# Rotary cross-attention and top-32 gene feed-forward over sixteen 128-row tiles

A Trainium2 kernel in raw Bass, and a series of changes to it. Each change is traced through the code, then its result is given.

The kernel gives each engine its own program: setup code, then (on all but sync) `begin()`, then a software pipeline whose `iteration(l, a, b, c, d)` works on up to five tiles at different stages. Sync and scalar DMAs bring in inputs and weights, the tensor engine transposes and multiplies into PSUM buffers such as `dense`, `score_b` and `gene`, and the scalar and vector engines split fp32 operands into high and low parts for `three_pass`. Pool applies the rotary products and adds the bias and the last residual. `stage_a` and `stage_b` first hold raw weights and are later reused as `probs`, `qk_sb`, `qk_cos`, `qk_sin`, `logit` and others. All order between engines comes from explicit semaphores, most of them raised once per tile and waited on at `t + 1`.

## The inputs

The reference program's inputs, by name, type and shape:

~~~text
x: float32 [16, 128, 512]
ctx_1024: float32 [16, 128, 256]
fside_BxSx2_0: float32 [16, 128, 2]
L0_xattn_Wq: float32 [512, 512]
L0_xattn_Wkv: float32 [256, 1024]
L0_xattn_Wout: float32 [512, 512]
L0_xattn_bout: float32 [512]
L0_ffn_Wc: float32 [1024, 512]
L0_ffn_temperature: float32 []
L0_ffn_genes: float32 [1024, 64]
L0_ffn_Wd: float32 [512, 64]
L0_ffn_Wu: float32 [512, 64]
L0_ffn_norm_w: float32 [512]
L0_ffn_scale: float32 []
~~~

## The kernel

This version passes the check below. Parts that the changes do not touch are left out, as marked.

~~~python
from contextlib import ExitStack
import concourse.bass as bass
from concourse import mybir
P = 128
TILES = 16
DIM, CTX = 512, 256
HEADS, HD = 32, 16
GENES, GD = 1024, 64
TOP = 32
XK, CK, GK = DIM // P, CTX // P, GENES // P
XSLOTS = 6
GROUPS = 4
GH = HEADS // GROUPS
LN_EPS = 1e-5
RMS_EPS = 2.0 ** -23
UNIT = 2048.0
REMOVED = -3.0e38
ROPE_FREQS = [10000.0 ** (-j / 4) for j in range(4)]
TWO_PI_HI, TWO_PI_LO = 6.28125, 6.283185307179586 - 6.28125
f32, f32r = mybir.dt.float32, mybir.dt.float32r
f16, i32 = mybir.dt.float16, mybir.dt.int32
ALU = mybir.AluOpType
ACT = mybir.ActivationFunctionType
def build(nc, x, ctx, pos, wq, wkv, wout, bout, wc, temp, genes, wd, wu, norm_w, scale, out):
    stack = ExitStack()
    with stack:
        def sb(name, shape, dt=f32):
            return stack.enter_context(nc.sbuf_tensor(name, shape, dt))
        def ps(name):
            return stack.enter_context(nc.psum_tensor(name, [P, 1024], f32))
        def sem(name):
            return stack.enter_context(nc.semaphore(name))
        wq_h, wq_l = sb("wq_h", [P, XK, DIM], f32r), sb("wq_l", [P, XK, DIM], f32r)
        wkv_h, wkv_l = sb("wkv_h", [P, CK, 2 * DIM], f32r), sb("wkv_l", [P, CK, 2 * DIM], f32r)
        wout_h, wout_l = sb("wout_h", [P, XK, DIM], f32r), sb("wout_l", [P, XK, DIM], f32r)
        wcT_h, wcT_l = sb("wcT_h", [P, XK, GENES], f32r), sb("wcT_l", [P, XK, GENES], f32r)
        wduT_h, wduT_l = sb("wduT_h", [2 * GD, 2 * DIM], f32r), sb("wduT_l", [GD, 2 * DIM], f32r)
        genes_sb = sb("genes_sb", [P, GK, 2 * GD])
        du_raw = sb("du_raw", [P, 2, XK, 2 * GD])
        bout_sb = sb("bout_sb", [P, DIM])
        norm_sb = sb("norm_sb", [P, XK])
        wc_scale = sb("wc_scale", [P, XK])
        up_scale = sb("up_scale", [P, XK])
        knob = sb("knob", [P, 4])
        minus_half = sb("minus_half", [P, 1])
        ident = sb("ident", [P, P])
        ident16 = sb("ident16", [P, P], f16)
        pos_raw = sb("pos_raw", [TILES, 2 * P])
        cos_t, sin_t = sb("cos_t", [P, TILES * 8]), sb("sin_t", [P, TILES * 8])
        stage_a = sb("stage_a", [P, 4096])
        stage_b = sb("stage_b", [P, 6144])
        wc_raw = stage_a[:, :].rearrange("p (g d) -> p g d", d=DIM)
        wq_raw = stage_b[:, 0:2048]
        wkv_raw = stage_b[:, 2048:4096]
        wout_raw = stage_b[:, 4096:6144]
        probs = [stage_a[:, 0:1024], stage_a[:, 1024:2048]]
        gene_w = stage_a[:, 2048:3072]
        gene_wT = stage_a[:, 3072:4096]
        qk_sb = stage_b[:, 0:1024]
        qk_cos, qk_sin = stage_b[:, 1024:2048], stage_b[:, 2048:3072]
        logit = stage_b[:, 3072:4096]
        rest = stage_b[:, 4096:5120]
        oT_sb = stage_b[:, 5120:6144]
        x_ring = sb("x_ring", [P, XSLOTS * DIM])
        ctx_sb = sb("ctx_sb", [P, CTX])
        xn = sb("xn", [P, DIM])
        xT_h, xT_l = sb("xT_h", [P, DIM], f32r), sb("xT_l", [P, DIM], f32r)
        cT_h, cT_l = sb("cT_h", [P, CTX], f32r), sb("cT_l", [P, CTX], f32r)
        turned = sb("turned", [P, 2 * DIM])
        parts = sb("parts", [P, 2 * HEADS, 4, HD], f16)
        qT, kT = sb("qT", [P, HEADS // 2 * P], f16), sb("kT", [P, HEADS // 2 * P], f16)
        v_ext = sb("v_ext", [P, HEADS, 32])
# ... lines 73 to 149 left out
        def slot(t):
            if isinstance(t, int):
                return x_ring[:, (t % XSLOTS) * DIM:(t % XSLOTS + 1) * DIM]
            return x_ring[:, bass.ds((t % XSLOTS) * DIM, DIM)]
        def trig(table, t):
            at = table[:, t * 8:(t + 1) * 8] if isinstance(t, int) else table[:, bass.ds(t * 8, 8)]
            return at.unsqueeze(1).broadcast_to([P, 2 * HEADS, 8])
        q_parts, k_parts = parts[:, 0:HEADS], parts[:, HEADS:2 * HEADS]
        def head_major(t, n):
            return t[:, n * DIM:(n + 1) * DIM].rearrange("p (h d) -> p h d", d=HD)
        def pair_in(n, m):
            at = n * HEADS + 2 * m
            return parts[:, at:at + 2].rearrange("p h l d -> p (h l d)")
        def rows_of(t, head):
            r = 64 * (head % 2)
            return t[r:r + 64, (head // 2) * P:(head // 2 + 1) * P]
# ... lines 166 to 169 left out
        def last_tile(t):
            return isinstance(t, int) and t == TILES - 1
        def first(t):
            return isinstance(t, int) and t == 0
        def hold(eng):
            eng.wait_ge(s_trig, 1)
        def run(eng, begin, filling, iteration, draining):
            begin()
# ... lines 178 to 184 left out
        def _(sp):
# ... lines 186 to 206 left out
            load_ctx(0)
            sp.dma_start(wkv_raw, wkv.rearrange("(k p) n -> p k n", p=P)).then_inc(s_wkv, 16)
            sp.wait_ge(s_x, 16)
            load_x(1)
# ... lines 211 to 226 left out
            def next_ctx(t):
                sp.wait_ge(s_cT, t + 1)
                load_ctx(t + 1)
# ... lines 230 to 234 left out
            def iteration(l, a, b, c, d):
                if l is not None and not (isinstance(l, int) and (l == 0 or l == TILES - 1)):
                    next_x(l)
                if a is not None and not (isinstance(a, int) and a == TILES - 1):
                    next_ctx(a)
                if b is not None:
                    shift(b)
                if d is not None:
                    store(d)
# ... lines 244 to 251 left out
        def _(pool):
            pool.memset(ident[:], 0.0).then_inc(s_pool_setup, 1)
            pool.wait_ge(s_pool_setup, 1)
            pool.affine_select(out=ident[:], in_=ident[:], compare_op=ALU.not_equal, fill=1.0, base=0,
                               pattern=[[-1, P]], channel_multiplier=1).then_inc(s_ident, 1)
            pool.memset(minus_half[:], -0.5).then_inc(s_pool_setup, 1)
            pool.wait_ge(s_pool_setup, 2)
# ... lines 259 to 261 left out
            def add_bout(t):
                hold(pool)
                pool.wait_ge(s_xn, t + 1)
                pool.tensor_tensor(slot(t), slot(t), bout_sb[:], ALU.add).then_inc(s_xb, 1)
            def rope(t, n):
                def halves(m):
                    return m[:, n * DIM:(n + 1) * DIM].rearrange("p (a j) -> p a j", j=8)
                hold(pool)
                pool.wait_ge((s_q_sb, s_k_sb)[n], t + 1)
                if not first(t):
                    pool.wait_ge(s_rot[n], t)
                pool.tensor_tensor(halves(qk_cos), halves(qk_sb), trig(cos_t, t), ALU.mult).then_inc(s_cosm[n], 1)
                pool.tensor_tensor(halves(qk_sin), halves(qk_sb), trig(sin_t, t), ALU.mult).then_inc(s_sinm[n], 1)
            def rope_sum(t, n):
                c = qk_cos[:, n * DIM:(n + 1) * DIM].rearrange("p (two h j) -> p two h j", two=2, j=8)
                s = qk_sin[:, n * DIM:(n + 1) * DIM].rearrange("p (two h j) -> p two h j", two=2, j=8)
                o = turned[:, n * DIM:(n + 1) * DIM].rearrange("p (h two j) -> p h two j", two=2, j=8)
                pool.wait_ge(s_cosm[n], t + 1)
                pool.wait_ge(s_sinm[n], t + 1)
                if not first(t):
                    pool.wait_ge(s_hi[n], t)
                    pool.wait_ge(s_lo[n], t)
                pool.tensor_tensor(o[:, :, 0], c[:, 0], s[:, 1], ALU.subtract)
                pool.tensor_tensor(o[:, :, 1], c[:, 1], s[:, 0], ALU.add).then_inc(s_rot[n], 1)
            def split_lo(t, n):
                pool.wait_ge(s_rot[n], t + 1)
                pool.wait_ge(s_hi[n], t + 1)
                if not first(t):
                    pool.wait_ge(s_tr[2 * n + 1], t)
                to = (q_parts[:, :, 1], k_parts[:, :, 2])[n]
                pool.tensor_tensor(to, head_major(turned, n), (q_parts, k_parts)[n][:, :, 0],
                                   ALU.subtract).then_inc(s_lo[n], 1)
            def ln2(t):
                pool.wait_ge(s_var2, t + 1)
                if not first(t):
                    pool.wait_ge(s_normx, t)
                pool.tensor_tensor(rstd2[:], var2[:], minus_half[:], ALU.pow).then_inc(s_norm2, 1)
            def finish(t):
                hold(pool)
                pool.wait_ge(s_t2, t + 1)
                pool.tensor_tensor(slot(t), slot(t), down[:], ALU.add).then_inc(s_y, 1)
            def iteration(l, a, b, c, d):
                if a is not None:
                    add_bout(a)
                    rope(a, 1)
                    rope(a, 0)
                    rope_sum(a, 0)
                    rope_sum(a, 1)
                    split_lo(a, 0)
                    split_lo(a, 1)
                if d is not None:
                    finish(d)
                if l is not None:
                    ln1(l)
                if b is not None:
                    ln2(b)
            filling = iteration
            def draining(l, a, b, c, d):
                if a is not None:
                    rope(a, 1)
# ... lines 322 to 331 left out
            def begin():
                ln1(0)
                pool.wait_ge(s_split_kv, 1)
                rope(0, 0)
                rope_sum(0, 0)
                ln1(1)
                rope(0, 1)
                rope_sum(0, 1)
                split_lo(0, 0)
                split_lo(0, 1)
                pool.wait_ge(s_small, 16 * 4)
                add_bout(0)
            run(pool, begin, filling, iteration, draining)
        @block.scalar
        def _(act):
            act.dma_start(wq_raw, wq.rearrange("(k p) n -> p k n", p=P)).then_inc(s_wq, 16)
            act.dma_start(norm_sb[:], norm_w).then_inc(s_small, 16)
            act.dma_start(knob[:, 0:1], temp.rearrange("(o n) -> o n", o=1).broadcast_to([P, 1])).then_inc(s_small, 16)
            act.dma_start(knob[:, 1:2], scale.rearrange("(o n) -> o n", o=1).broadcast_to([P, 1])).then_inc(s_small, 16)
            act.wait_ge(s_angle, 1)
            nc.scalar.activation(sin_t[:], angle[:, 0], ACT.Sin)
            nc.scalar.activation(cos_t[:], angle[:, 1], ACT.Sin).then_inc(s_trig, 1)
            act.wait_ge(s_wq, 16)
            for k in range(XK):
                last = nc.scalar.activation(
                    wq_h[:, k].rearrange("p (two a) -> p two a", two=2),
                    wq_raw[:, k * DIM:(k + 1) * DIM].rearrange("p (a two) -> p two a", two=2),
                    ACT.Copy, scale=0.25)
            last.then_inc(s_wq_h, 1)
            def split_wkv():
                act.wait_ge(s_wkv, 16)
                for k in range(CK):
                    raw = wkv_raw[:, k * 1024:(k + 1) * 1024]
                    nc.scalar.activation(wkv_h[:, k, 0:DIM].rearrange("p (two a) -> p two a", two=2),
                                         raw[:, 0:DIM].rearrange("p (a two) -> p two a", two=2), ACT.Copy)
                    last = nc.scalar.activation(wkv_h[:, k, DIM:1024], raw[:, DIM:1024], ACT.Copy)
                last.then_inc(s_wkv_h, 1)
            def wout_hi():
                act.wait_ge(s_wout, 16)
                nc.scalar.activation(wout_h[:].rearrange("p k n -> p (k n)"), wout_raw,
                                     ACT.Copy).then_inc(s_wout_h, 1)
            def wcT_hi(k):
                act.wait_ge(s_scales, 1)
                act.wait_ge(s_wcT, k + 1)
                nc.scalar.activation(wcT_h[:, k], wcT_bank[k][:], ACT.Copy,
                                     scale=wc_scale[:, k:k + 1]).then_inc(s_wcT_h, 1)
            def duT_hi():
                act.wait_ge(s_duT, 1)
                nc.scalar.activation(wduT_h[:], score_b[:], ACT.Copy).then_inc(s_duT_h, 1)
            def ctx_hi(t):
                act.wait_ge(s_cT, t + 1)
                if not first(t):
                    act.wait_ge(s_v, t)
                nc.scalar.activation(cT_h[:], dense[:, 512:512 + CTX], ACT.Copy).then_inc(s_cT_h, 1)
            def x_hi(t):
                act.wait_ge(s_xT, t + 1)
                if not first(t):
                    act.wait_ge(s_q, t)
                nc.scalar.activation(xT_h[:], dense[:, 0:DIM], ACT.Copy).then_inc(s_xT_h, 1)
            def read_q(t):
                act.wait_ge(s_q, t + 1)
                if not first(t):
                    act.wait_ge(s_cosm[0], t)
                    act.wait_ge(s_sinm[0], t)
                nc.scalar.activation(qk_sb[:, 0:DIM], dense[:, 0:DIM], ACT.Copy).then_inc(s_q_sb, 1)
            def read_k(t):
                act.wait_ge(s_k, t + 1)
                if not first(t):
                    act.wait_ge(s_cosm[1], t)
                    act.wait_ge(s_sinm[1], t)
                nc.scalar.activation(qk_sb[:, DIM:2 * DIM], dense[:, 512:1024], ACT.Copy).then_inc(s_k_sb, 1)
            def read_v(t):
                act.wait_ge(s_v, t + 1)
                if not first(t):
                    act.wait_ge(s_av[3], t)
                nc.scalar.activation(v_ext[:, :, 0:HD], score_b[:, 0:DIM].rearrange("p (h d) -> p h d", d=HD),
                                     ACT.Copy).then_inc(s_v_sb, 1)
            def split_hi(t, n):
                act.wait_ge(s_rot[n], t + 1)
# ... lines 411 to 413 left out
                nc.scalar.activation(to, head_major(turned, n).unsqueeze(2).broadcast_to([P, HEADS, 2, HD]),
                                     ACT.Copy).then_inc(s_hi[n], 1)
            def read_qkT(t, n):
                act.wait_ge(s_tr[n], t + 1)
# ... lines 418 to 420 left out
                src = dense[:, (n % 2) * 512:(n % 2 + 1) * 512].bitcast(f16)
                nc.scalar.activation(dst, src, ACT.Copy).then_inc(s_trr[n], 1)
            def read_neg_max(t):
                act.wait_ge(s_nmT, t + 1)
                if not first(t):
                    act.wait_ge(s_shift, t * 64)
                nc.scalar.activation(neg_maxT[:], score_a[:, 0:64].bitcast(f16), ACT.Copy).then_inc(s_nmT_sb, 1)
            def exp_group(t, g):
                act.wait_ge(s_st[g], t + 1)
# ... lines 430 to 434 left out
            def read_oT(t, n):
# ... lines 436 to 438 left out
                nc.scalar.activation(oT_sb[:, n * 512:(n + 1) * 512], dense[:, n * 512:(n + 1) * 512],
                                     ACT.Copy).then_inc(s_oT[n], 1)
            def attn_hi(t):
                act.wait_ge(s_aT, t + 1)
                if not first(t):
                    act.wait_ge(s_proj, t)
                nc.scalar.activation(aT_h[:], gene[:, 0:DIM], ACT.Copy).then_inc(s_aT_h, 1)
            def y_hi(t):
                act.wait_ge(s_yT, t + 1)
                if not first(t):
                    act.wait_ge(s_lg[1], t)
                nc.scalar.activation(yT_h[:], gene[:, 0:DIM], ACT.Copy).then_inc(s_yT_h, 1)
            def read_logits(t, n):
                act.wait_ge(s_lg[n], t + 1)
# ... lines 453 to 455 left out
                nc.scalar.activation(logit[:, n * 512:(n + 1) * 512], gene[:, n * 512:(n + 1) * 512],
                                     ACT.Copy).then_inc(s_lgr[n], 1)
            def gene_exp(t):
                act.wait_ge(s_ntop, t + 1)
# ... lines 460 to 462 left out
            def read_wT(t, n):
# ... lines 464 to 466 left out
                nc.scalar.activation(gene_wT[:, n * 512:(n + 1) * 512], gene[:, n * 512:(n + 1) * 512],
                                     ACT.Copy).then_inc(s_wTr[n], 1)
            def e_hi(t):
                act.wait_ge(s_eT, t + 1)
                if not first(t):
                    act.wait_ge(s_upp, t)
                nc.scalar.activation(eT_h[:], gene[:, 0:P], ACT.Copy).then_inc(s_eT_h, 1)
            def tanh(t):
                act.wait_ge(s_dn, t + 1)
# ... lines 476 to 479 left out
            def iteration(l, a, b, c, d):
                if a is not None:
                    ctx_hi(a)
                    x_hi(a)
                if c is not None:
                    y_hi(c)
                if a is not None:
                    read_k(a)
                if b is not None:
                    read_neg_max(b)
                if c is not None:
                    read_logits(c, 0)
                    read_logits(c, 1)
                if a is not None:
                    read_q(a)
                if b is not None:
                    exp_group(b, 0)
                    exp_group(b, 1)
                if d is not None:
                    read_wT(d, 0)
                    read_wT(d, 1)
                if b is not None:
                    exp_group(b, 2)
                    read_oT(b, 0)
                    exp_group(b, 3)
                if d is not None:
                    e_hi(d)
                if a is not None:
                    split_hi(a, 0)
                if b is not None:
                    read_oT(b, 1)
                if a is not None:
                    split_hi(a, 1)
                if d is not None:
                    tanh(d)
                if a is not None:
                    read_qkT(a, 0)
                    read_qkT(a, 1)
                if b is not None:
                    attn_hi(b)
                if a is not None:
                    read_qkT(a, 2)
                if c is not None:
                    gene_exp(c)
                if a is not None:
                    read_qkT(a, 3)
                    read_v(a)
# ... lines 527 to 574 left out
            def begin():
                x_hi(0)
                ctx_hi(0)
                split_wkv()
                read_q(0)
                read_k(0)
                wout_hi()
                read_v(0)
                split_hi(0, 0)
                wcT_hi(0)
                wcT_hi(1)
                split_hi(0, 1)
                wcT_hi(2)
                wcT_hi(3)
                duT_hi()
                for n in range(4):
                    read_qkT(0, n)
            run(act, begin, filling, iteration, draining)
        @block.vector
        def _(dve):
# ... lines 595 to 607 left out
            step(nc.vector.scalar_tensor_tensor(angle[:, 0], turns, -TWO_PI_HI, angle[:, 0], ALU.mult, ALU.add))
            step(nc.vector.scalar_tensor_tensor(angle[:, 0], turns, -TWO_PI_LO, angle[:, 0], ALU.mult, ALU.add))
            step(nc.vector.tensor_scalar(angle[:, 0], angle[:, 0], 3.1415925, -3.1415925, ALU.min, ALU.max))
            step(nc.vector.tensor_scalar(angle[:, 2], angle[:, 0], -1.0, None, ALU.mult))
            step(nc.vector.tensor_tensor(angle[:, 1], angle[:, 0], angle[:, 2], ALU.max))
            nc.vector.tensor_scalar(angle[:, 1], angle[:, 1], -1.0, 1.5707963, ALU.mult, ALU.add).then_inc(s_angle, 1)
            dve.wait_ge(s_ident, 1)
            nc.vector.tensor_copy(ident16[:], ident[:])
            nc.vector.memset(v_ext[:, :, HD:32], 0.0)
# ... lines 617 to 620 left out
            def scales():
                dve.wait_ge(s_small, 16 * 4)
                step(nc.vector.tensor_scalar(knob[:, 2:3], knob[:, 0:1], 0.1, None, ALU.max))
                step(nc.vector.reciprocal(knob[:, 2:3], knob[:, 2:3]))
                nc.vector.tensor_scalar(wc_scale[:], norm_sb[:], knob[:, 2:3], None, ALU.mult).then_inc(s_scales, 1)
                step(nc.vector.tensor_scalar(up_scale[:], norm_sb[:], knob[:, 1:2], None, ALU.mult))
            def scale_up():
                dve.wait_ge(s_du, 64)
                nc.vector.tensor_tensor(du_raw[:, 1], du_raw[:, 1],
                                        up_scale[:].unsqueeze(2).broadcast_to([P, XK, 2 * GD]),
                                        ALU.mult).then_inc(s_up, 1)
            def wout_lo():
                dve.wait_ge(s_wout_h, 1)
                nc.vector.tensor_tensor(wout_l[:].rearrange("p k n -> p (k n)"), wout_raw,
                                        wout_h[:].rearrange("p k n -> p (k n)").bitcast(f32),
                                        ALU.subtract).then_inc(s_split_out, 1)
            def wcT_lo(k):
                dve.wait_ge(s_wcT_h, k + 1)
                nc.vector.scalar_tensor_tensor(wcT_l[:, k], wcT_bank[k][:], wc_scale[:, k:k + 1],
                                               wcT_h[:, k].bitcast(f32), ALU.mult,
                                               ALU.subtract).then_inc(s_split_wcT, 1)
            def duT_lo():
                dve.wait_ge(s_duT_h, 1)
                nc.vector.tensor_tensor(wduT_l[:], score_b[0:GD, :], wduT_h[0:GD].bitcast(f32),
                                        ALU.subtract).then_inc(s_split_duT, 1)
            def norm1_stats(t):
                dve.wait_ge(s_ident, 1)
                dve.wait_ge(s_x, (t + 1) * 16)
                nc.vector.bn_stats(bn1[:], slot(t)).then_inc(s_bn1, 1)
                dve.wait_ge(s_ident, 1)
                dve.wait_ge(s_bn1, t + 1)
                nc.vector.bn_aggr(mv1[:], bn1[:]).then_inc(s_mv1, 1)
                dve.wait_ge(s_mv1, t + 1)
                nc.vector.tensor_scalar(var1[:], mv1[:, 1:2], LN_EPS, None, ALU.add).then_inc(s_var1, 1)
            def norm1_apply(t):
                dve.wait_ge(s_rstd1, t + 1)
                if not first(t):
                    dve.wait_ge(s_xT, t)
                nc.vector.tensor_scalar(xn[:], slot(t), mv1[:, 0:1], rstd1[:], ALU.subtract,
                                        ALU.mult).then_inc(s_xn, 1)
            def ctx_lo(t):
                dve.wait_ge(s_cT_h, t + 1)
                nc.vector.tensor_tensor(cT_l[:], dense[:, 512:512 + CTX], cT_h[:].bitcast(f32),
                                        ALU.subtract).then_inc(s_cT_l, 1)
            def x_lo(t):
                dve.wait_ge(s_xT_h, t + 1)
                nc.vector.tensor_tensor(xT_l[:], dense[:, 0:DIM], xT_h[:].bitcast(f32),
                                        ALU.subtract).then_inc(s_xT_l, 1)
            def group_max(t, g):
                dve.wait_ge(s_sc[g], t + 1)
# ... lines 671 to 675 left out
            def negate_max(t):
# ... lines 677 to 681 left out
                if not first(t):
                    dve.wait_ge(s_nmT, t)
                nc.vector.tensor_scalar(high, maxima, -1.0 / UNIT, None, ALU.mult).then_inc(s_nmh, 1)
                dve.wait_ge(s_nmh, t + 1)
                nc.vector.scalar_tensor_tensor(low, maxima, -1.0 / UNIT, high, ALU.mult, ALU.subtract).then_inc(s_nml, 1)
            def normalise(t):
                o = score_b[:].rearrange("p (h e) -> p h e", e=32)
# ... lines 689 to 693 left out
                nc.vector.tensor_tensor(attn[:].rearrange("p (h d) -> p h d", d=HD), o[:, :, 0:HD],
                                        inv_sum[:].unsqueeze(2).broadcast_to([P, HEADS, HD]),
                                        ALU.mult).then_inc(s_attn, 1)
            def attn_lo(t):
                dve.wait_ge(s_aT_h, t + 1)
                nc.vector.tensor_tensor(aT_l[:], gene[:, 0:DIM], aT_h[:].bitcast(f32),
                                        ALU.subtract).then_inc(s_aT_l, 1)
            def residual(t):
                dve.wait_ge(s_proj, t + 1)
                dve.wait_ge(s_xb, t + 1)
                nc.vector.tensor_tensor(slot(t), gene[:, 512:1024], slot(t), ALU.add).then_inc(s_x1, 1)
            def norm2_stats(t):
                hold(dve)
                dve.wait_ge(s_x1, t + 1)
                nc.vector.bn_stats(bn2[:], slot(t)).then_inc(s_bn2, 1)
                hold(dve)
                dve.wait_ge(s_bn2, t + 1)
                nc.vector.bn_aggr(mv2[:], bn2[:]).then_inc(s_mv2, 1)
                dve.wait_ge(s_mv2, t + 1)
                nc.vector.tensor_scalar(var2[:], mv2[:, 1:2], 1.0 + RMS_EPS, RMS_EPS * LN_EPS, ALU.mult,
                                        ALU.add).then_inc(s_var2, 1)
            def norm2_apply(t):
# ... lines 716 to 718 left out
                nc.vector.tensor_scalar(yn[:], slot(t), mv2[:, 0:1], rstd2[:], ALU.subtract,
                                        ALU.mult).then_inc(s_yn, 1)
            def y_lo(t):
                dve.wait_ge(s_yT_h, t + 1)
                nc.vector.tensor_tensor(yT_l[:], gene[:, 0:DIM], yT_h[:].bitcast(f32),
                                        ALU.subtract).then_inc(s_yT_l, 1)
            def keep_norm(t):
                dve.wait_ge(s_norm2, t + 1)
# ... lines 727 to 747 left out
            def negate_top(t):
                dve.wait_ge(s_top[0], t + 1)
                if not first(t):
                    dve.wait_ge(s_gexp, t)
                nc.vector.tensor_scalar(neg_top[:], top[:, 0:1], -1.0, None, ALU.mult).then_inc(s_ntop, 1)
            def mask(t):
                dve.wait_ge(s_rem[3], t + 1)
                dve.wait_ge(s_gexp, t + 1)
                nc.vector.scalar_tensor_tensor(gene_w, rest, REMOVED, gene_w, ALU.is_equal, ALU.mult,
                                               accum_out=gene_sum[:]).then_inc(s_gw, 1)
                dve.wait_ge(s_gw, t + 1)
# ... lines 759 to 763 left out
                if not first(t):
                    dve.wait_ge(s_t2, t)
                nc.vector.tensor_tensor(up_factor[:], normx[:, 1:2], inv_gene_sum[:], ALU.mult).then_inc(s_upf, 1)
            def e_lo(t):
                dve.wait_ge(s_eT_h, t + 1)
                if not first(t):
                    dve.wait_ge(s_upp, t)
                nc.vector.tensor_copy(eT_hl[0:GD], eT_h[0:GD].bitcast(f32))
                nc.vector.tensor_tensor(eT_hl[GD:2 * GD], gene[GD:2 * GD, 0:P],
                                        eT_h[GD:2 * GD].bitcast(f32), ALU.subtract).then_inc(s_eT_l, 1)
            def combine(t):
                dve.wait_ge(s_tanh, t + 1)
                dve.wait_ge(s_normx, t + 1)
                nc.vector.scalar_tensor_tensor(down[:], slot(t), normx[:, 0:1], down[:], ALU.subtract,
                                               ALU.mult).then_inc(s_t1, 1)
                dve.wait_ge(s_t1, t + 1)
                dve.wait_ge(s_upp, t + 1)
                dve.wait_ge(s_upf, t + 1)
                nc.vector.scalar_tensor_tensor(down[:], down[:], up_factor[:], gene[:, 512:1024], ALU.mult,
                                               ALU.mult).then_inc(s_t2, 1)
            norm1_stats(0)
            norm1_apply(0)
            dve.wait_ge(s_wq_h, 1)
            for k in range(XK):
                last = nc.vector.scalar_tensor_tensor(
                    wq_l[:, k].rearrange("p (two a) -> p two a", two=2),
                    wq_raw[:, k * DIM:(k + 1) * DIM].rearrange("p (a two) -> p two a", two=2), 0.25,
                    wq_h[:, k].bitcast(f32).rearrange("p (two a) -> p two a", two=2), ALU.mult, ALU.subtract)
            last.then_inc(s_split_q, 1)
            x_lo(0)
            ctx_lo(0)
            dve.wait_ge(s_wkv_h, 1)
            for k in range(CK):
                raw = wkv_raw[:, k * 1024:(k + 1) * 1024]
                nc.vector.tensor_tensor(wkv_l[:, k, 0:DIM].rearrange("p (two a) -> p two a", two=2),
                                        raw[:, 0:DIM].rearrange("p (a two) -> p two a", two=2),
                                        wkv_h[:, k, 0:DIM].bitcast(f32).rearrange("p (two a) -> p two a", two=2),
                                        ALU.subtract)
                last = nc.vector.tensor_tensor(wkv_l[:, k, DIM:1024], raw[:, DIM:1024],
                                               wkv_h[:, k, DIM:1024].bitcast(f32), ALU.subtract)
            last.then_inc(s_split_kv, 1)
            def iteration(l, a, b, c, d):
                if b is not None:
                    group_max(b, 0)
                if c is not None:
                    norm2_apply(c)
                if a is not None:
                    ctx_lo(a)
                if b is not None:
                    group_max(b, 1)
                if c is not None:
                    y_lo(c)
                if b is not None:
                    group_max(b, 2)
                    group_max(b, 3)
                    negate_max(b)
                if d is not None:
                    mask(d)
                if a is not None:
                    x_lo(a)
                if c is not None:
                    find_top(c, 0)
                    remove_top(c, 0)
                    find_top(c, 1)
                    negate_top(c)
                if l is not None:
                    norm1_stats(l)
                if c is not None:
                    remove_top(c, 1)
                    find_top(c, 2)
                if d is not None:
                    e_lo(d)
                if c is not None:
                    remove_top(c, 2)
                    find_top(c, 3)
                if b is not None:
                    normalise(b)
                if d is not None:
                    combine(d)
                if b is not None:
                    attn_lo(b)
                if c is not None:
                    remove_top(c, 3)
                    keep_norm(c)
                if l is not None:
                    norm1_apply(l)
                if b is not None:
                    residual(b)
                    norm2_stats(b)
            filling = iteration
            def draining(l, a, b, c, d):
# ... lines 855 to 862 left out
                if a is not None:
                    x_lo(a)
                if b is not None:
                    group_max(b, 2)
# ... lines 867 to 880 left out
                if c is not None:
                    find_top(c, 2)
                    negate_top(c)
                    remove_top(c, 2)
                if b is not None:
                    normalise(b)
                if d is not None:
                    combine(d)
                if b is not None:
                    attn_lo(b)
                if c is not None:
                    find_top(c, 3)
                    keep_norm(c)
                    remove_top(c, 3)
                if b is not None:
                    residual(b)
                    norm2_stats(b)
            def begin():
                scales()
                norm1_stats(1)
                wcT_lo(0)
                scale_up()
                norm1_apply(1)
                wcT_lo(1)
                for k in range(2, 4):
                    wcT_lo(k)
                wout_lo()
                duT_lo()
            run(dve, begin, filling, iteration, draining)
        @block.tensor
        def _(pe):
            pe.wait_ge(s_ident, 1)
            pe.wait_ge(s_pos, 16)
            for c in range(2):
                last = nc.tensor.transpose(dense[:, c * TILES:(c + 1) * TILES], pos_raw[:, c:2 * P:2],
                                           ident[0:TILES, 0:TILES])
            last.then_inc(s_posT, 1)
            def wcT(k):
                pe.wait_ge(s_wc, 16)
                if k == 3:
                    pe.wait_ge(s_split_wcT, 1)
                for g in range(GK):
                    last = nc.tensor.transpose(wcT_bank[k][:, g * P:(g + 1) * P], wc_raw[:, g, k * P:(k + 1) * P], ident[:])
                last.then_inc(s_wcT, 1)
            def duT():
                pe.wait_ge(s_up, 1)
                pe.wait_ge(s_split_wcT, 2)
                for n in range(2):
                    for k in range(XK):
                        last = nc.tensor.transpose(score_b[:, n * DIM + k * P:n * DIM + (k + 1) * P],
                                                   du_raw[:, n, k], ident[:])
# ... lines 932 to 941 left out
            def columns(w, at):
                return lambda k: w[:, k, at:at + 512]
            def transpose_x(t):
                pe.wait_ge(s_xn, t + 1)
                if not first(t):
                    pe.wait_ge(s_trr[2], t)
                for k in range(XK):
                    last = nc.tensor.transpose(dense[:, k * P:(k + 1) * P], xn[:, k * P:(k + 1) * P], ident[:])
                last.then_inc(s_xT, 1)
            def transpose_ctx(t):
                pe.wait_ge(s_ctx, (t + 1) * 16)
                if not first(t):
                    pe.wait_ge(s_trr[3], t)
                for k in range(CK):
                    last = nc.tensor.transpose(dense[:, 512 + k * P:512 + (k + 1) * P],
                                               ctx_sb[:, k * P:(k + 1) * P], ident[:])
                last.then_inc(s_cT, 1)
            def project_q(t):
                pe.wait_ge(s_xT_h, t + 1)
                pe.wait_ge(s_xT_l, t + 1)
                three_pass(dense[:, 0:512], (xT_h, xT_l), (columns(wq_h, 0), columns(wq_l, 0)),
                           XK).then_inc(s_q, 1)
            def project_k(t):
                pe.wait_ge(s_cT_h, t + 1)
                pe.wait_ge(s_cT_l, t + 1)
                three_pass(dense[:, 512:1024], (cT_h, cT_l), (columns(wkv_h, 0), columns(wkv_l, 0)),
                           CK).then_inc(s_k, 1)
            def project_v(t):
                if not first(t):
                    pe.wait_ge(s_attn, t)
                three_pass(score_b[:, 0:512], (cT_h, cT_l), (columns(wkv_h, 512), columns(wkv_l, 512)),
                           CK).then_inc(s_v, 1)
            def transpose_qk(t, n):
                if n == 0:
# ... lines 976 to 1055 left out
            def project_out(t):
                pe.wait_ge(s_aT_h, t + 1)
                pe.wait_ge(s_aT_l, t + 1)
                if not isinstance(t, int) or t >= 2:
                    pe.wait_ge(s_t2, t - 1)
                three_pass(gene[:, 512:1024], (aT_h, aT_l), (columns(wout_h, 0), columns(wout_l, 0)),
                           XK).then_inc(s_proj, 1)
            def transpose_y(t):
                pe.wait_ge(s_yn, t + 1)
# ... lines 1065 to 1067 left out
            def logits(t, n):
# ... lines 1069 to 1071 left out
                three_pass(gene[:, n * 512:(n + 1) * 512], (yT_h, yT_l),
                           (columns(wcT_h, n * 512), columns(wcT_l, n * 512)), XK).then_inc(s_lg[n], 1)
            def transpose_w(t, n):
                pe.wait_ge(s_gw, t + 1)
# ... lines 1076 to 1097 left out
            def iteration(l, a, b, c, d):
                if b is not None:
                    scores(b, 0)
                    scores(b, 1)
                if a is not None:
                    transpose_ctx(a)
                    transpose_x(a)
                if b is not None:
                    scores(b, 2)
                if c is not None:
                    transpose_y(c)
                if a is not None:
                    project_k(a)
                if b is not None:
                    scores(b, 3)
                if c is not None:
                    logits(c, 0)
                if b is not None:
                    transpose_neg_max(b)
                if c is not None:
                    logits(c, 1)
                if a is not None:
                    project_q(a)
                if b is not None:
                    scoresT(b, 0)
                if d is not None:
                    transpose_w(d, 0)
                if b is not None:
                    scoresT(b, 1)
                if d is not None:
                    transpose_w(d, 1)
                if b is not None:
                    values(b, 0)
                    scoresT(b, 2)
                    values(b, 1)
                    scoresT(b, 3)
                if d is not None:
                    express(d)
                if b is not None:
                    values(b, 2)
                    values(b, 3)
                if d is not None:
                    down_up(d)
                if b is not None:
                    transpose_o(b)
                if a is not None:
                    transpose_qk(a, 0)
                    transpose_qk(a, 1)
                if b is not None:
                    transpose_attn(b)
                if a is not None:
                    transpose_qk(a, 2)
                    transpose_qk(a, 3)
                if b is not None:
                    project_out(b)
                if a is not None:
                    project_v(a)
# ... lines 1155 to 1195 left out
                    transpose_qk(a, 0)
                if b is not None:
                    values(b, 3)
                if d is not None:
                    down_up(d)
                if b is not None:
                    transpose_o(b)
                if a is not None:
                    transpose_qk(a, 1)
                    transpose_qk(a, 2)
                if b is not None:
                    transpose_attn(b)
                if a is not None:
                    project_v(a)
                    transpose_qk(a, 3)
                if b is not None:
                    project_out(b)
            def begin():
                transpose_x(0)
                transpose_ctx(0)
                pe.wait_ge(s_consts, 1)
                pe.wait_ge(s_split_q, 1)
                project_q(0)
                pe.wait_ge(s_split_kv, 1)
                project_k(0)
                project_v(0)
                wcT(0)
                pe.wait_ge(s_v_sb, 1)
                wcT(1)
                wcT(2)
                wcT(3)
                duT()
                for n in range(4):
                    transpose_qk(0, n)
                pe.wait_ge(s_genes, 32)
                pe.wait_ge(s_split_out, 1)
                pe.wait_ge(s_split_wcT, 4)
                pe.wait_ge(s_split_duT, 1)
            run(pe, begin, filling, iteration, draining)
NAMES = ['x', 'ctx_1024', 'fside_BxSx2_0', 'L0_xattn_Wq', 'L0_xattn_Wkv', 'L0_xattn_Wout', 'L0_xattn_bout',
         'L0_ffn_Wc', 'L0_ffn_temperature', 'L0_ffn_genes', 'L0_ffn_Wd', 'L0_ffn_Wu', 'L0_ffn_norm_w',
         'L0_ffn_scale']
def kernel(**inputs):
# ... lines 1239 to 1243 left out
    for name in NAMES:
        a = np.ascontiguousarray(inputs[name])
        a = a.reshape(a.shape or (1,))
        if name == 'L0_ffn_norm_w':
            a = np.ascontiguousarray(a.reshape(XK, P).T)
        arrays[name + "_dram"] = a
        args.append(nc.dram_tensor(name + "_dram", a.shape, mybir.dt.from_np(a.dtype), kind="ExternalInput").ap())
    out = nc.dram_tensor("out_dram", (TILES, P, DIM), f32, kind="ExternalOutput").ap()
# ... lines 1252 to 1255 left out
~~~

## The check

Each version is built for the chip and then run in the instruction-level simulator with its race detector on. The run must end, and the outputs must be finite and agree with the reference within bounds. A version can fail by a data race (a PSUM bank conflict among them), a semaphore race, a deadlock, NaN or inf, wrong values, a read of memory that it has not written, or a refusal by the build. The simulator fills memory that was never written with NaN and refuses most reads of bytes that still belong to an earlier tile.

## Change 1, to the kernel above

~~~diff
--- before.py
+++ after.py
@@ -644,10 +644,10 @@
                 nc.vector.tensor_tensor(wduT_l[:], score_b[0:GD, :], wduT_h[0:GD].bitcast(f32),
                                         ALU.subtract).then_inc(s_split_duT, 1)
             def norm1_stats(t):
-                dve.wait_ge(s_ident, 1)
+                hold(dve)
                 dve.wait_ge(s_x, (t + 1) * 16)
                 nc.vector.bn_stats(bn1[:], slot(t)).then_inc(s_bn1, 1)
-                dve.wait_ge(s_ident, 1)
+                hold(dve)
                 dve.wait_ge(s_bn1, t + 1)
                 nc.vector.bn_aggr(mv1[:], bn1[:]).then_inc(s_mv1, 1)
                 dve.wait_ge(s_mv1, t + 1)
~~~

The change makes `norm1_stats` call `hold(dve)`, a wait on `s_trig`, at the two points where it waited on `s_ident`. Two things are to be checked: whether the scalar engine can raise `s_trig` without anything that the vector engine issues after the first `norm1_stats(0)` wait, and whether every vector access that relied on the replaced `s_ident` waits is still ordered by another wait.

`hold` is `eng.wait_ge(s_trig, 1)`. `s_trig` is raised on the scalar engine's `cos_t` activation, behind `act.wait_ge(s_angle, 1)`; above that wait the scalar program only starts four DMAs. `s_angle` is raised by the vector engine's last `tensor_scalar` on `angle[:, 1]`, which stands above `norm1_stats(0)` in the vector program. The vector engine has thus issued what the scalar engine needs before it stops at the first `hold(dve)`. A `wait_ge` takes nothing from the count, so the calls for later tiles find `s_trig` at 1.

The replaced waits stood for Pool's `affine_select` on `ident`. The vector engine's copy `nc.vector.tensor_copy(ident16[:], ident[:])` has its own `dve.wait_ge(s_ident, 1)`, which stays. `norm1_stats` touches `slot(t)`, `bn1`, `mv1` and `var1`. `bn_stats` reads the tile once `s_x` is at `(t + 1) * 16`, `bn_aggr` reads `bn1` once `s_bn1` is at `t + 1`, and the `var1` line reads `mv1` once `s_mv1` is at `t + 1`. Those waits remain, so every access keeps its order.

Verdict: it passes the check.

Result: the version passed the check.

## Change 2, to the kernel above

~~~diff
--- before.py
+++ after.py
@@ -300,6 +300,7 @@
                 hold(pool)
                 pool.wait_ge(s_t2, t + 1)
                 pool.tensor_tensor(slot(t), slot(t), down[:], ALU.add).then_inc(s_y, 1)
+            pool.wait_ge(s_trig, 1)
             def iteration(l, a, b, c, d):
                 if a is not None:
                     add_bout(a)
~~~

The change adds a wait on `s_trig` to the Pool program, after the definition of `finish` and ahead of `begin()`. Two things are to be checked: whether everything that the chain through `s_posT` and `s_angle` to `s_trig` needs from Pool is issued above the new wait, and whether that chain completes without the `s_rstd1` that `ln1(0)` supplies below it.

Pool raises `s_ident` on its `affine_select`, and that line stands above the new wait, together with both `memset` calls and `pool.wait_ge(s_pool_setup, 2)`. The tensor engine's first lines wait on `s_ident` and `s_pos`, transpose `pos_raw` into `dense` and raise `s_posT`. The vector engine ends its angle work with `.then_inc(s_angle, 1)`. The scalar engine, which has only started four DMAs by then, waits for that and raises `s_trig` on the `cos_t` activation. Pool's part in this chain is `ident`, and it is issued before Pool stops.

`ln1(0)` is the first call of Pool's `begin()`, below the new wait. The vector engine needs its result at `dve.wait_ge(s_rstd1, t + 1)` in `norm1_apply(0)`, which comes after the raise of `s_angle`. The scalar wait on `s_angle` is above `x_hi(0)`, and the `pos_raw` transposes are above `transpose_x(0)`. The vector engine may park on `s_rstd1`, but `s_trig` still reaches 1, Pool goes on to `ln1(0)`, and `s_rstd1` follows. `s_trig` stays at 1 for the later `hold(pool)` calls.

Verdict: it passes the check.

Result: the version passed the check.

## Change 3, to the kernel above

~~~diff
--- before.py
+++ after.py
@@ -50,8 +50,8 @@
         stage_a = sb("stage_a", [P, 4096])
         stage_b = sb("stage_b", [P, 6144])
         wc_raw = stage_a[:, :].rearrange("p (g d) -> p g d", d=DIM)
-        wq_raw = stage_b[:, 0:2048]
-        wkv_raw = stage_b[:, 2048:4096]
+        wkv_raw = stage_b[:, 0:2048]
+        wq_raw = stage_b[:, 2048:4096]
         wout_raw = stage_b[:, 4096:6144]
         probs = [stage_a[:, 0:1024], stage_a[:, 1024:2048]]
         gene_w = stage_a[:, 2048:3072]
~~~

The change exchanges the places of `wq_raw` and `wkv_raw` in `stage_b`, so that each now lies under different later buffers. Two things are to be checked: whether the write of `qk_sb` in `read_q(0)` is ordered after the vector engine's last read of `wkv_raw`, and whether Pool's first writes of `qk_sin` are ordered after the last read of `wq_raw`.

`read_q(0)` makes the scalar engine write `qk_sb[:, 0:DIM]`, which is `stage_b[:, 0:512]`, after `act.wait_ge(s_q, t + 1)`. These columns now belong to `wkv_raw`, whose k = 0 part is `stage_b[:, 0:1024]`. The vector engine reads `raw[:, 0:DIM]` of that part for `wkv_l`, below `x_lo(0)`, `ctx_lo(0)` and `dve.wait_ge(s_wkv_h, 1)`.

`s_q` comes from `project_q(0)`, which stands behind waits on `s_split_q`, `s_xT_h` and `s_xT_l` and above `pe.wait_ge(s_split_kv, 1)`. So `s_q` at 1 proves vector work through `x_lo(0)` only. `split_wkv()`, issued just before `read_q(0)`, raises the `s_wkv_h` that lets the vector reads begin. The write of columns 0 to 511 and those reads are unordered: a data race on `stage_b`, where q can replace raw weights.

`qk_sin` now covers `wq_raw` columns. Pool's `rope(0, 0)` writes it after `s_q_sb`, which follows `s_q` and so `s_split_q`, raised by the last vector read of `wq_raw`; the scalar reads precede that through `s_wq_h`. This place holds, and the race at `read_q(0)` stands.

Verdict: it fails with a data race.

Result: the version failed with a data race.

~~~text
RaceCondition: Single-core race (core 0)
WRITE(stage_b) without proper synchronization with prior op READ(stage_b) which is DVE instruction #28, but this WRITE is only synchronized with DVE instructions through #26.
Prior Instruction I-1075 : DVE TensorTensor wait:S[wkv_h_done]>=1 out=[dt.float32r@wkv_l_set:[[2048, 128], [1, 512]]] in=[dt.float32@stage_b_set:[[6144, 128], [1, 2], [2, 256]], dt.float32@wkv_h_set:[[2048, 128], [1, 512]]] op=AluOpType.subtract 
Current Instruction I-511 : ACT Activation wait:S[q_in_psum]>=1 out=[dt.float32@stage_b_set:[[6144, 128], [1, 512]]] in=[dt.float32@dense_set:[[1024, 128], [1, 512]], 0, 1, 0] func=ActivationFunctionType.Copy  update:S[q_read]++1
~~~
